# A change to a kernel

A Trainium2 kernel in raw Bass. Each change is traced through the code before it is run; then its result is given, and at the end why.

## The inputs

From the reference program:

~~~python
kernel_name = 'mk_audio_tower_d1_tok_audfeat512_r4_428c8b'
~~~

The reference program's inputs, by name, type and shape:

~~~text
x: float32 [16, 512, 128]
L0_tok_W0: float32 [128, 1024]
L0_tok_b0: float32 [128]
L0_tok_pos0: float32 [1, 127, 128]
L0_tok_W1: float32 [128, 2048]
L0_tok_b1: float32 [128]
L0_tok_pos1: float32 [1, 63, 128]
L0_tok_W2: float32 [128, 4096]
L0_tok_b2: float32 [128]
L0_tok_pos2: float32 [1, 31, 128]
L0_tok_scale_emb: float32 [3, 128]
L0_attn_w_qkv: float32 [384, 128]
L0_attn_w_agg: float32 [128, 128]
L0_attn_b_agg: float32 [128]
L0_ffn_expert_weights: float32 [1024, 2]
L0_ffn_expert_indices: int32 [1024, 2]
L0_ffn_w1: float32 [8, 128, 512]
L0_ffn_w2: float32 [8, 512, 128]
~~~

## The kernel

This version passes the check below. Parts that the changes do not touch are left out, as marked.

~~~python
from contextlib import ExitStack
import concourse.bass as bass
from concourse import mybir
F32 = mybir.dt.float32
F32R = mybir.dt.float32r
I32 = mybir.dt.int32
U32 = mybir.dt.uint32
ALU = mybir.AluOpType
ACT = mybir.ActivationFunctionType
AX_X = mybir.AxisListType.X
P = 128
BATCH, CTX = 16, 512
PATCHES = (8, 16, 32)
N_SCALE = tuple((CTX - p) // (p // 2) + 1 for p in PATCHES)
N_AT = (0, N_SCALE[0], N_SCALE[0] + N_SCALE[1])
N = sum(N_SCALE)
N0, N1 = P, N - P
NE = N + 1
TAPS = sum(PATCHES)
TAP_AT = (0, PATCHES[0], PATCHES[0] + PATCHES[1])
R4 = 4
GROUP = 4
HEADS, DH = 8, 16
HALF = HEADS // 2
EPS = 1e-5
T_FFN, TOP_K, EXPERTS, FFN = 1024, 2, 8, 512
TJ = T_FFN // P
COLS = TJ * TOP_K
# ... lines 29 to 37 stand in the diff
        def sb(name, shape, dt=F32):
            return ctx.enter_context(nc.sbuf_tensor(name, shape, dt))
        def sem(name):
            return ctx.enter_context(nc.semaphore(name))
        x_sb = sb("x_sb", [P, BATCH, R4, CTX // R4])
        wt_sb = sb("wt_sb", [P, TAPS, P])
        pos_sb = sb("pos_sb", [P, N])
        bias_sb = sb("bias_sb", [P, 6])
        comb = sb("comb", [P, N])
        wqkv_sb = sb("wqkv_sb", [P, 3 * P])
        wagg_sb = sb("wagg_sb", [P, P])
        bagg_sb = sb("bagg_sb", [P, P])
        c_sb = sb("c_sb", [P, C_END])
        sel_r = sb("sel_r", [P, 4, 4, P], F32R)
        ident_r = sb("ident_r", [P, P], F32R)
# ... lines 53 to 60 left out
        eps_t = sb("eps_t", [P, TJ])
        mhalf_t = sb("mhalf_t", [P, TJ])
        z_sb = sb("z_sb", [P, 2, P])
        zT = sb("zT", [P, N])
        qk_hi = sb("qk_hi", [P, 2, NE], F32R)
        qk_lo = sb("qk_lo", [P, 2, NE], F32R)
        v_aug = sb("v_aug", [P, 2, 2, HEADS, 32])
        q_st = sb("q_st", [P, HALF, NE], F32R)
        k_st = sb("k_st", [P, HALF, NE], F32R)
        nmax = sb("nmax", [P, 2, HALF, P], F32R)
        probs = sb("probs", [P, 2, 2, 2, 2, NE])
# ... lines 72 to 75 left out
        h1 = sb("h1", [P, 2, 2, P])
        w1_sb = sb("w1_sb", [P, EXPERTS, FFN])
        w2_sb = sb("w2_sb", [P, EXPERTS, FC, P])
        ew_sb = sb("ew_sb", [P, TJ, TOP_K])
        ei_sb = sb("ei_sb", [P, TJ, TOP_K], I32)
        ei_f = sb("ei_f", [P, COLS])
        onehot = sb("onehot", [P, COLS, EXPERTS])
        before = sb("before", [P, COLS + 1, EXPERTS])
# ... lines 84 to 91 left out
        slot_u = sb("slot_u", [P, COLS], U32)
# ... lines 93 to 96 left out
        h1m = sb("h1m", [P, TJ, P])
        stats2 = sb("stats2", [P, TJ, 6])
        mv2 = sb("mv2", [P, TJ, 2])
# ... lines 100 to 110 stand in the diff
        m_ps = ctx.enter_context(nc.psum_tensor("m_ps", [P, 2, 512], F32))
        z_dram = nc.dram_tensor("z_slots", (N_TILES * P, P), F32, kind="Internal").ap()
# ... lines 113 to 121 stand in the diff
        consts_r = sem("consts_r")
        comb_step, comb_ready = sem("comb_step"), sem("comb_ready")
        tok_done, hT_ready = sem("tok_done"), sem("hT_ready")
        h_turned, h_ready = sem("h_turned"), sem("h_ready")
        stats_ready, mv_ready = sem("stats_ready"), sem("mv_ready")
# ... lines 127 to 130 left out
        stacked, q_st_ready, k_st_ready = sem("stacked"), sem("q_st_ready"), sem("k_st_ready")
        s1_done, max_ready = sem("s1_done"), sem("max_ready")
        max_placed, q_shifted = sem("max_placed"), sem("q_shifted")
        s2_done, probs_ready = sem("s2_done"), sem("probs_ready")
# ... lines 135 to 137 left out
        agg_done, h1_ready = sem("agg_done"), sem("h1_ready")
        stored, h1_free = sem("stored"), sem("h1_free")
        route = sem("route")
        onehot_ready, counted = sem("onehot_ready"), sem("counted")
        routed = sem("routed")
# ... lines 143 to 156 stand in the diff
        def _(sp):
# ... lines 158 to 175 stand in the diff
            sp.dma_start(w1_sb[:], w1.rearrange("e h f -> h e f")).then_inc(w1_in, 16)
            sp.dma_start(w2_sb[:], w2.rearrange("e (c p) d -> p e c d", p=P)).then_inc(w2_in, 16)
            sp.wait_ge(zero_set, 1)
# ... lines 179 to 215 stand in the diff
        def _(pool):
            g = nc.gpsimd
            g.memset(zero[:], 0.0).then_inc(zero_set, 1)
# ... lines 219 to 227 left out
            def stage1(b, par):
                pool.wait_ge(mv_ready, b * 2 + 2)
                g.tensor_tensor(var_eps[:], mv[:, :, 1], eps_t[:, 0:2], ALU.add).then_inc(eps_added, 1)
                pool.wait_ge(eps_added, b + 1)
                g.tensor_tensor(rstd[:], var_eps[:], mhalf_t[:, 0:2], ALU.pow).then_inc(rstd_ready, 1)
                pool.wait_ge(h_ready, b + 1)
# ... lines 234 to 261 stand in the diff
            def stage1_head(b, first=False):
                if not first:
                    act.wait_ge(hb_ready, b)
                act.wait_ge(h_turned, b + 1)
                s.copy(h_sb[:], m_ps[:, 0, 0:2 * P].rearrange("p (t d) -> p t d", t=2)).then_inc(h_ready, 1)
            def stage1_zT(b):
                act.wait_ge(z_turned, b + 1)
                s.copy(zT[:], m_ps[:, 1, 0:N]).then_inc(zT_ready, 1)
            def stage1_hi(b):
                act.wait_ge(qk_done, b + 1)
                s.copy(qk_hi[:, :, 0:N], m_ps[:, 0, 0:2 * N].rearrange("p (w n) -> p w n", w=2)).then_inc(hi_ready, 1)
            def stage1_v(b, par):
# ... lines 274 to 352 stand in the diff
                            ALU.is_equal).then_inc(onehot_ready, 1)
            link(v.memset(before[:, 0, :], 0.0))
            dve.wait_ge(counted, 2)
# ... lines 356 to 372 left out
            link(v.tensor_copy(slot_u[:], slot_f[:]))
            link(v.tensor_tensor(te_t[:], end_e[:].unsqueeze(1).to_broadcast([P, N_TILES, EXPERTS]),
                                 c_sb[:, C_TILE:C_TILE + N_TILES * EXPERTS].rearrange("p (i e) -> p i e", e=EXPERTS),
# ... lines 376 to 381 stand in the diff
                                         tok_ps[:, 1, 0:GROUP * N_SCALE[1]],
                                         tok_ps[:, 1, GROUP * N_SCALE[1]:GROUP * (N_SCALE[1] + N_SCALE[2])])):
                    a, n = N_AT[i], N_SCALE[i]
# ... lines 385 to 387 left out
            def stage1_stats(b):
# ... lines 389 to 395 left out
            def stage1_z(b):
                dve.wait_ge(rstd_ready, b + 1)
                for t in range(2):
                    v.tensor_scalar(z_sb[:, t, :], h_sb[:, t, :], mv[:, t, 0:1], rstd[:, t:t + 1],
                                    ALU.subtract, ALU.mult).then_inc(z_ready, 1)
            def stage1_lo(b):
                dve.wait_ge(hi_ready, b + 1)
                v.tensor_tensor(qk_lo[:, :, 0:N], m_ps[:, 0, 0:2 * N].rearrange("p (w n) -> p w n", w=2),
                                qk_hi[:, :, 0:N].bitcast(F32), ALU.subtract).then_inc(lo_ready, 1)
            def stage1_max(b, t):
                n = TILE_N[t]
                for f in range(2):
                    dve.wait_ge(s1_done, b * 4 + (2 * t + f + 1))
# ... lines 409 to 418 stand in the diff
                    n = TILE_N[t]
                    o = m_ps[0:n, 1, 256 * t:256 * (t + 1)].rearrange("p (h e) -> p h e", e=32)
                    v.reciprocal(rden[0:n, t, :], o[:, :, DH]).then_inc(rden_ready, 1)
                dve.wait_ge(rden_ready, b * 2 + 2)
                for t in range(2):
                    n = TILE_N[t]
                    o = m_ps[0:n, 1, 256 * t:256 * (t + 1)].rearrange("p (h e) -> p h e", e=32)
                    v.tensor_tensor(o_sb[0:n, t, :].rearrange("p (h d) -> p h d", d=DH), o[:, :, 0:DH],
                                    rden[0:n, t, :].unsqueeze(2).to_broadcast([n, HEADS, DH]),
                                    ALU.mult).then_inc(o_ready, 1)
            def stage2_h1(b, par):
                dve.wait_ge(agg_done, b + 1)
                dve.wait_ge(hb_ready, b + 1)
# ... lines 432 to 510 stand in the diff
                for c in range(lo, hi):
                    i = 0 if c < TAP_AT[1] else 1 if c < TAP_AT[2] else 2
                    t = c - TAP_AT[i]
# ... lines 514 to 521 left out
            def h_turn(b, j, g=None):
                if g is not None:
                    pe.wait_ge(hT_ready, g * 3 + 3)
                pe.transpose(m_ps[:, 0, 0:P], hT[:, j, 0:N0], ident)
                pe.transpose(m_ps[0:N1, 0, P:2 * P], hT[:, j, N0:N], ident).then_inc(h_turned, 1)
            def z_turn(b):
                pe.wait_ge(z_ready, b * 2 + 2)
                pe.transpose(m_ps[:, 1, 0:N0], z_sb[:, 0, :], ident)
                pe.transpose(m_ps[:, 1, N0:N], z_sb[0:N1, 1, :], ident[0:N1, 0:N1]).then_inc(z_turned, 1)
            def project(b):
                pe.wait_ge(zT_ready, b + 1)
                for w in range(2):
                    mm = pe.matmul(m_ps[:, 0, w * N:(w + 1) * N], wqkv_sb[:, w * P:(w + 1) * P], zT[:],
                                   start=True, stop=True)
                mm.then_inc(qk_done, 1)
                pe.matmul(m_ps[:, 1, 0:P], zT[:, 0:N0], wqkv_sb[:, 2 * P:3 * P], start=True, stop=True)
                pe.matmul(m_ps[0:N1, 1, P:2 * P], zT[:, N0:N], wqkv_sb[:, 2 * P:3 * P],
# ... lines 539 to 549 stand in the diff
                for jj in range(2):
                    for r in range(2):
                        j = 2 * f + jj
                        mm = pe.matmul(s_ps[0:n, 2 * f + r, jj * NE:(jj + 1) * NE],
# ... lines 554 to 584 stand in the diff
                    pe.wait_ge(lo_ready, b + 2)
                for r in range(2):
                    for t in range(2):
                        n = TILE_N[t]
                        for j in range(HALF):
                            mm = pe.matmul(m_ps[32 * j:32 * j + 32, 0, r * N:(r + 1) * N],
# ... lines 591 to 602 left out
            def on_turn(b):
                pe.wait_ge(o_ready, b * 2 + 2)
                pe.transpose(m_ps[:, 0, 0:N0], o_sb[:, 0, :], ident)
                pe.transpose(m_ps[:, 0, N0:N], o_sb[0:N1, 1, :], ident[0:N1, 0:N1]).then_inc(on_turned, 1)
            def aggregate(b):
                pe.wait_ge(oT_ready, b + 1)
                pe.matmul(m_ps[:, 1, 0:P], o_T[:, 0:N0], wagg_sb[:], start=True, stop=True)
# ... lines 610 to 626 stand in the diff
            pe.wait_ge(small_in, 16 * 5)
            project(0)
# ... lines 629 to 688 stand in the diff
                pe.matmul(s_ps[:, par, :], zsT[:, par, :], w1_sb[:, bass.ds(e, 1), :].rearrange("p a f -> p (a f)"),
                          start=True, stop=True).then_inc(hid_done, 1)
            def hid_turn(i, par):
                pe.wait_ge(hid_ready, i + 1)
                for c in range(FC):
                    mm = pe.transpose(s_ps[:, 2 + par, c * P:(c + 1) * P], hid[:, par, c * P:(c + 1) * P], ident)
                mm.then_inc(hid_turned, 1)
            def down(i, par):
                e = pe.value_load(te_i[0:1, bass.ds(i, 1)], min_val=0, max_val=EXPERTS - 1)
                pe.wait_ge(hidT_ready, i + 1)
                for c in range(FC):
                    mm = pe.matmul(m_ps[:, 1, 0:P], hidT[:, par, c, :],
# ... lines 701 to 709 stand in the diff
                if more_h:
                    hid_turn(i + 1, 1 - par)
                if more_z:
# ... lines 713 to 730 stand in the diff
    sel = np.zeros((P, 4, HALF, P), np.float32)
    for r in range(2):
        for j in range(HALF):
            for d in range(DH):
                src = (HALF * r + j) * DH + d
# ... lines 736 to 776 left out
~~~

## The check

Each version is built for the chip and then run in the instruction-level simulator with its race detector on. The run must end, and the outputs must be finite and agree with the reference within bounds. A version can fail by a data race, a semaphore race, a deadlock, NaN or inf, wrong values, a read of memory that it has not written, or a refusal by the build. The simulator fills memory that was never written with NaN and refuses most reads of bytes that still belong to an earlier tile.

## Change 1, to the kernel above

~~~diff
--- before.py
+++ after.py
@@ -29,9 +29,16 @@
 FC = FFN // P
 N_TILES = T_FFN * TOP_K // P + EXPERTS - 1
 TILE_N = (N0, N1)
-C_IDENT, C_SEL, C_TRI, C_ONES, C_IOTA, C_THR, C_LT, C_TILE, C_KONE, C_END = (
-    0, P, P + 16 * P, P + 17 * P, P + 18 * P, P + 19 * P, P + 20 * P, P + 20 * P + 64,
-    P + 20 * P + 64 + N_TILES * EXPERTS, P + 20 * P + 64 + N_TILES * EXPERTS + 1)
+RING = 4
+ROUNDS = (N_TILES - 3) // RING
+assert ROUNDS * RING + 3 == N_TILES
+G_PREP, G_LAST = BATCH // GROUP - 2, BATCH // GROUP - 1
+FFN_BATCHES = -(-T_FFN // N)
+WT_PARTS = ((0, 8), (8, 24), (24, 40), (40, 56))
+C_IDENT, C_TRI, C_ONES, C_IOTA, C_THR, C_LT, C_TILE = 0, P, 2 * P, 3 * P, 4 * P, 5 * P, 5 * P + 64
+C_KONE = C_TILE + N_TILES * EXPERTS
+C_SEL = C_KONE + 1
+C_END = C_SEL + 16 * P
 MAX_ROW = 48
 def build(nc, x, wt, pos, bias, wqkv, wagg, bagg, consts, ew, ei, w1, w2, out):
     with ExitStack() as ctx:
@@ -100,11 +107,11 @@
         var_eps2 = sb("var_eps2", [P, TJ])
         rstd2 = sb("rstd2", [P, TJ])
         z2 = sb("z2", [P, TJ, P])
-        zs = sb("zs", [P, 2, P])
+        zs = sb("zs", [P, RING, P])
         zsT = sb("zsT", [P, 2, P])
         hid = sb("hid", [P, 2, FFN])
         hidT = sb("hidT", [P, 2, FC, P])
-        y_sb = sb("y_sb", [P, 2, P])
+        y_sb = sb("y_sb", [P, RING, P])
         g_sb = sb("g_sb", [P, COLS, P])
         tok_ps = ctx.enter_context(nc.psum_tensor("tok_ps", [P, 2, 512], F32))
         s_ps = ctx.enter_context(nc.psum_tensor("s_ps", [P, 4, 512], F32))
@@ -113,9 +120,10 @@
         y_dram = nc.dram_tensor("y_slots", (N_TILES * P, P), F32, kind="Internal").ap()
         ident = c_sb[:, C_IDENT:C_IDENT + P]
         out_rows = out.rearrange("b n d -> (b n) d")
-        consts_in, small_in, idx_in = sem("consts_in"), sem("small_in"), sem("idx_in")
+        consts_in, sel_in, small_in = sem("consts_in"), sem("sel_in"), sem("small_in")
+        idx_in, ew_in = sem("idx_in"), sem("ew_in")
         x_in = [sem(f"x_in{g}") for g in range(BATCH // GROUP)]
-        wt_in = [sem(f"wt_in{s}") for s in range(3)]
+        wt_in = [sem(f"wt_in{s}") for s in range(len(WT_PARTS))]
         w1_in, w2_in = sem("w1_in"), sem("w2_in")
         zero_set, z_cleared = sem("zero_set"), sem("z_cleared")
         pads_set, psum_set = sem("pads_set"), sem("psum_set")
@@ -143,14 +151,14 @@
         h1m_in, stats2_ready, mv2_ready = sem("h1m_in"), sem("stats2_ready"), sem("mv2_ready")
         eps2_added, rstd2_ready, z2_ready = sem("eps2_added"), sem("rstd2_ready"), sem("z2_ready")
         scattered = sem("scattered")
-        zs_in = [sem("zs_in0"), sem("zs_in1")]
+        zs_in = [sem(f"zs_in{i}") for i in range(RING)]
         zs_turned, zsT_ready = sem("zs_turned"), sem("zsT_ready")
         hid_done, hid_ready = sem("hid_done"), sem("hid_ready")
         hid_turned, hidT_ready = sem("hid_turned"), sem("hidT_ready")
         y_done, y_ready = sem("y_done"), sem("y_ready")
-        y_out = [sem("y_out0"), sem("y_out1")]
-        gathered = sem("gathered")
-        combine = sem("combine")
+        y_out = [sem(f"y_out{i}") for i in range(RING)]
+        gathered = [sem(f"gathered{i}") for i in range(COLS // 4)]
+        combined = sem("combined")
         final_out = sem("final_out")
         block = ctx.enter_context(nc.Block())
         @block.sync
@@ -158,18 +166,14 @@
             def load_x(g):
                 gs = slice(GROUP * g, GROUP * (g + 1))
                 sp.dma_start(x_sb[:, gs], x[:, gs]).then_inc(x_in[g], 16)
-            def load_wt(s):
-                ts = slice(TAP_AT[s], TAP_AT[s] + PATCHES[s])
-                sp.dma_start(wt_sb[:, ts], wt[:, ts]).then_inc(wt_in[s], 16)
+            def load_wt(n):
+                lo, hi = WT_PARTS[n]
+                sp.dma_start(wt_sb[:, lo:hi], wt[:, lo:hi]).then_inc(wt_in[n], 16)
             load_wt(0)
             load_x(0)
-            sp.dma_start(c_sb[:], consts).then_inc(consts_in, 16)
             load_wt(1)
             load_wt(2)
-            for dst, src in ((pos_sb, pos), (bias_sb, bias), (wqkv_sb, wqkv), (wagg_sb, wagg), (bagg_sb, bagg)):
-                sp.dma_start(dst[:], src).then_inc(small_in, 16)
-            sp.dma_start(ei_sb[:], ei.rearrange("(j p) k -> p j k", p=P)).then_inc(idx_in, 16)
-            sp.dma_start(ew_sb[:], ew.rearrange("(j p) k -> p j k", p=P)).then_inc(idx_in, 16)
+            load_wt(3)
             load_x(1)
             load_x(2)
             load_x(3)
@@ -179,37 +183,41 @@
             sp.dma_start(z_dram.rearrange("(i p) d -> p i d", p=P),
                          zero[:].unsqueeze(1).to_broadcast([P, N_TILES, P])).then_inc(z_cleared, 16)
             def store_h1(b, par):
+                to = out[b] if isinstance(b, int) else out[bass.ds(b, 1)].squeeze(0)
                 sp.wait_ge(h1_ready, b + 1)
-                sp.dma_start(out[bass.ds(b, 1), 0:N0, :].squeeze(0) if not isinstance(b, int) else out[b, 0:N0, :],
-                             h1[:, par, 0, :]).then_inc(stored, 16)
-                sp.dma_start(out[bass.ds(b, 1), N0:N, :].squeeze(0) if not isinstance(b, int) else out[b, N0:N, :],
-                             h1[0:N1, par, 1, :]).then_inc(stored, 16)
+                sp.dma_start(to[0:N0, :], h1[:, par, 0, :]).then_inc(stored, 16)
+                sp.dma_start(to[N0:N, :], h1[0:N1, par, 1, :]).then_inc(stored, 16)
                 sp.wait_ge(stored, b * 32 + 32)
                 sp.sem_inc(h1_free, 1)
-            with sp.Fori(0, BATCH // 2) as i:
+            with sp.Fori(0, G_PREP * GROUP // 2) as i:
                 for par in range(2):
                     store_h1(i * 2 + par, par)
+            sp.wait_ge(stored, 32 * FFN_BATCHES)
             sp.dma_start(h1m[:], out_rows[0:T_FFN].rearrange("(j p) d -> p j d", p=P)).then_inc(h1m_in, 16)
+            def load_zs(i, slot):
+                sp.dma_start(zs[:, slot, :], z_dram[bass.ds(i * P, P), :]).then_inc(zs_in[slot], 16)
+            def store_y(i, slot):
+                sp.wait_ge(y_ready, i + 1)
+                sp.dma_start(y_dram[bass.ds(i * P, P), :], y_sb[:, slot, :]).then_inc(y_out[slot], 16)
+            for b in range(G_PREP * GROUP, G_LAST * GROUP - 1):
+                store_h1(b, b % 2)
             sp.wait_ge(scattered, 16 * COLS)
-            def load_zs(i, par):
-                sp.dma_start(zs[:, par, :], z_dram[bass.ds(i * P, P), :]).then_inc(zs_in[par], 16)
-            def store_y(i, par):
-                sp.wait_ge(y_ready, i + 1)
-                sp.dma_start(y_dram[bass.ds(i * P, P), :], y_sb[:, par, :]).then_inc(y_out[par], 16)
-            load_zs(0, 0)
-            load_zs(1, 1)
-            def step(i, par, more):
-                if more:
+            for i in range(RING):
+                load_zs(i, i)
+            store_h1(G_LAST * GROUP - 1, 1)
+            with sp.Fori(0, ROUNDS - 1) as k:
+                for slot in range(RING):
+                    sp.wait_ge(zs_turned, k * RING + (slot + 1))
+                    load_zs(k * RING + (slot + RING), slot)
+                    store_y(k * RING + slot, slot)
+            for i in range((ROUNDS - 1) * RING, N_TILES):
+                if i + RING < N_TILES:
                     sp.wait_ge(zs_turned, i + 1)
-                    load_zs(i + 2, par)
-                store_y(i, par)
-            with sp.Fori(0, (N_TILES - 3) // 2) as k:
-                for par in range(2):
-                    step(k * 2 + par, par, True)
-            step(N_TILES - 3, (N_TILES - 3) % 2, True)
-            step(N_TILES - 2, (N_TILES - 2) % 2, False)
-            step(N_TILES - 1, (N_TILES - 1) % 2, False)
-            sp.wait_ge(combine, COLS)
+                    load_zs(i + RING, i % RING)
+                store_y(i, i % RING)
+            for b in range(G_LAST * GROUP, BATCH):
+                store_h1(b, b % 2)
+            sp.wait_ge(combined, COLS)
             sp.dma_start(out_rows[0:T_FFN].rearrange("(j p) d -> p j d", p=P), h1m[:]).then_inc(final_out, 16)
             sp.wait_ge(final_out, 16)
         @block.gpsimd
@@ -234,28 +242,36 @@
                 g.tensor_tensor(hb[:, par], h_sb[:], bagg_sb[:].unsqueeze(1).to_broadcast([P, 2, P]),
                                 ALU.add).then_inc(hb_ready, 1)
             pool.wait_ge(small_in, 16 * 5)
-            with pool.Fori(0, BATCH // 2) as i:
+            with pool.Fori(0, G_PREP * GROUP // 2) as i:
                 for par in range(2):
                     stage1(i * 2 + par, par)
-            pool.wait_ge(mv2_ready, TJ)
-            g.tensor_tensor(var_eps2[:], mv2[:, :, 1], eps_t[:], ALU.add).then_inc(eps2_added, 1)
-            pool.wait_ge(eps2_added, 1)
-            g.tensor_tensor(rstd2[:], var_eps2[:], mhalf_t[:], ALU.pow).then_inc(rstd2_ready, 1)
-            pool.wait_ge(routed, 1)
-            pool.wait_ge(z_cleared, 16)
-            for j in range(TJ):
-                pool.wait_ge(z2_ready, j + 1)
-                for k in range(TOP_K):
-                    c = j * TOP_K + k
-                    g.indirect_dma_start(
-                        z_dram, bass.IndirectOffsetOnAxis(ap=slot_u[:, c:c + 1], axis=0),
-                        z2[:, j, :], None).then_inc(scattered, 16)
-            for par in range(2):
-                pool.wait_ge(y_out[par], 16 * ((N_TILES + 1 - par) // 2))
-            for c in range(COLS):
+            def scatter(c):
+                pool.wait_ge(z2_ready, c // TOP_K + 1)
+                g.indirect_dma_start(
+                    z_dram, bass.IndirectOffsetOnAxis(ap=slot_u[:, c:c + 1], axis=0),
+                    z2[:, c // TOP_K, :], None).then_inc(scattered, 16)
+            def gather(c):
                 g.indirect_dma_start(
                     g_sb[:, c, :], None, y_dram,
-                    bass.IndirectOffsetOnAxis(ap=slot_u[:, c:c + 1], axis=0)).then_inc(gathered, 16)
+                    bass.IndirectOffsetOnAxis(ap=slot_u[:, c:c + 1], axis=0)).then_inc(gathered[c // 4], 16)
+            for b in range(G_PREP * GROUP, BATCH):
+                stage1(b, b % 2)
+                if b == G_PREP * GROUP + 1:
+                    pool.wait_ge(mv2_ready, TJ)
+                    g.tensor_tensor(var_eps2[:], mv2[:, :, 1], eps_t[:], ALU.add).then_inc(eps2_added, 1)
+                    pool.wait_ge(eps2_added, 1)
+                    g.tensor_tensor(rstd2[:], var_eps2[:], mhalf_t[:], ALU.pow).then_inc(rstd2_ready, 1)
+                    pool.wait_ge(routed, 1)
+                    pool.wait_ge(z_cleared, 16)
+                if b in (G_PREP * GROUP + 2, G_PREP * GROUP + 3):
+                    for c in range(COLS // 2):
+                        scatter(c + COLS // 2 * (b % 2))
+                if b == G_LAST * GROUP + 1:
+                    for slot in range(RING):
+                        pool.wait_ge(y_out[slot], 16 * len(range(slot, N_TILES, RING)))
+                if b in (G_LAST * GROUP + 1, G_LAST * GROUP + 2):
+                    for c in range(COLS // 2):
+                        gather(c + COLS // 2 * ((b + 1) % 2))
         @block.scalar
         def _(act):
             s = nc.scalar
@@ -274,79 +290,91 @@
                 act.wait_ge(v_done, b + 1)
                 s.copy(v_aug[:, par, :, :, 0:DH],
                        m_ps[:, 1, 0:2 * P].rearrange("p (t h d) -> p t h d", t=2, h=HEADS)).then_inc(v_ready, 1)
-            def stage1_stack(b):
-                act.wait_ge(stacked, b * 2 + 1)
-                s.copy(q_st[:].rearrange("p (a j) n -> p a (j n)", a=2), s_ps[:, 0:2, 0:2 * NE]).then_inc(q_st_ready, 1)
-                act.wait_ge(stacked, b * 2 + 2)
-                s.activation(k_st[:].rearrange("p (a j) n -> p a (j n)", a=2), s_ps[:, 2:4, 0:2 * NE],
-                             ACT.Identity, bias=c_sb[:, C_KONE:C_KONE + 1]).then_inc(k_st_ready, 1)
-            def exps(b, t):
+            def stage1_k(b):
                 for f in range(2):
-                    act.wait_ge(s2_done, b * 4 + (2 * t + f + 1))
-                    n = TILE_N[t]
-                    s.activation(probs[0:n, t, f].rearrange("p r j n -> p r (j n)"),
-                                 s_ps[0:n, 2 * f:2 * f + 2, 0:2 * NE], ACT.Exp,
-                                 scale=DH ** -0.5).then_inc(probs_ready, 1)
+                    act.wait_ge(stacked, b * 2 + (f + 1))
+                    s.activation(k_st[:, 2 * f:2 * f + 2, :].rearrange("p j n -> p (j n)"),
+                                 s_ps[:, 2 * f + 1, 0:2 * NE], ACT.Identity,
+                                 bias=c_sb[:, C_KONE:C_KONE + 1]).then_inc(k_st_ready, 1)
+            def exps(b, t, f):
+                n = TILE_N[t]
+                act.wait_ge(s2_done, b * 4 + (2 * t + f + 1))
+                s.activation(probs[0:n, t, f].rearrange("p r j n -> p r (j n)"),
+                             s_ps[0:n, 2 * f:2 * f + 2, 0:2 * NE], ACT.Exp,
+                             scale=DH ** -0.5).then_inc(probs_ready, 1)
             def stage2_oraw(b):
                 act.wait_ge(pv_done, b + 1)
                 s.copy(o_raw[:], m_ps[:, 0, 0:2 * N].rearrange("p (r n) -> p r n", r=2)).then_inc(o_raw_ready, 1)
             def stage2_oT(b):
                 act.wait_ge(on_turned, b + 1)
                 s.copy(o_T[:], m_ps[:, 0, 0:N]).then_inc(oT_ready, 1)
-            def stage1(b, par):
-                stage1_head(b, True)
-                stage1_zT(b)
-                stage1_hi(b)
-                stage1_v(b, par)
-                stage1_stack(b)
-            def slot(b, par):
-                stage1_head(b + 1)
-                stage1_zT(b + 1)
-                exps(b, 0)
-                stage1_hi(b + 1)
-                exps(b, 1)
+            def slot(b, par, j):
+                if j < GROUP - 1:
+                    stage1_head(b + 1)
+                exps(b, 0, 0)
+                exps(b, 0, 1)
+                if j < GROUP - 1:
+                    stage1_zT(b + 1)
+                    exps(b, 1, 0)
+                    stage1_hi(b + 1)
+                    exps(b, 1, 1)
+                else:
+                    stage1_head(b + 1)
+                    exps(b, 1, 0)
+                    exps(b, 1, 1)
+                    stage1_zT(b + 1)
+                    stage1_hi(b + 1)
+                stage1_k(b + 1)
                 stage1_v(b + 1, 1 - par)
                 stage2_oraw(b)
-                stage1_stack(b + 1)
                 stage2_oT(b)
-            act.wait_ge(pads_set, 2)
-            act.wait_ge(consts_in, 16)
-            stage1(0, 0)
-            with act.Fori(0, BATCH // GROUP - 1) as g:
-                for j in range(GROUP):
-                    slot(g * GROUP + j, j % 2)
-            for b in range(BATCH - GROUP, BATCH - 1):
-                slot(b, b % 2)
-            exps(BATCH - 1, 0)
-            exps(BATCH - 1, 1)
-            stage2_oraw(BATCH - 1)
-            stage2_oT(BATCH - 1)
             def gelu(i, par):
                 act.wait_ge(hid_done, i + 1)
                 s.activation(hid[:, par, :], s_ps[:, par, :], ACT.Gelu).then_inc(hid_ready, 1)
-            with act.Fori(0, N_TILES // 2) as k:
-                for par in range(2):
-                    gelu(k * 2 + par, par)
-            gelu(N_TILES - 1, (N_TILES - 1) % 2)
+            act.dma_start(ei_sb[:], ei.rearrange("(j p) k -> p j k", p=P)).then_inc(idx_in, 16)
+            act.dma_start(c_sb[:, 0:C_SEL], consts[:, 0:C_SEL]).then_inc(consts_in, 16)
+            for dst, src in ((pos_sb, pos), (bias_sb, bias), (wqkv_sb, wqkv), (wagg_sb, wagg), (bagg_sb, bagg)):
+                act.dma_start(dst[:], src).then_inc(small_in, 16)
+            act.dma_start(c_sb[:, C_SEL:C_END], consts[:, C_SEL:C_END]).then_inc(sel_in, 16)
+            act.dma_start(ew_sb[:], ew.rearrange("(j p) k -> p j k", p=P)).then_inc(ew_in, 16)
+            act.wait_ge(pads_set, 2)
+            act.wait_ge(consts_in, 16)
+            stage1_head(0, True)
+            stage1_zT(0)
+            stage1_hi(0)
+            stage1_k(0)
+            stage1_v(0, 0)
+            with act.Fori(0, G_PREP) as g:
+                for j in range(GROUP):
+                    slot(g * GROUP + j, j % 2, j)
+            for j in range(GROUP):
+                slot(G_PREP * GROUP + j, j % 2, j)
+            for i in range(RING):
+                gelu(i, i % 2)
+            with act.Fori(1, ROUNDS) as k:
+                for i in range(RING):
+                    gelu(k * RING + i, i % 2)
+            for i in range(ROUNDS * RING, N_TILES):
+                gelu(i, i % 2)
+            for j in range(GROUP - 1):
+                slot(G_LAST * GROUP + j, j % 2, j)
+            for t in range(2):
+                for f in range(2):
+                    exps(BATCH - 1, t, f)
+            stage2_oraw(BATCH - 1)
+            stage2_oT(BATCH - 1)
         @block.vector
         def _(dve):
             v = nc.vector
             v.memset(m_ps[:], 0.0).then_inc(psum_set, 1)
             dve.wait_ge(consts_in, 16)
             v.tensor_copy(ident_r[:], ident).then_inc(consts_r, 1)
-            v.tensor_copy(sel_r[:].rearrange("p a j m -> p (a j m)"),
-                          c_sb[:, C_SEL:C_SEL + 16 * P]).then_inc(consts_r, 1)
-            dve.wait_ge(small_in, 16 * 5)
-            for i in range(3):
-                v.tensor_scalar(comb[:, N_AT[i]:N_AT[i] + N_SCALE[i]], pos_sb[:, N_AT[i]:N_AT[i] + N_SCALE[i]],
-                                bias_sb[:, i:i + 1], bias_sb[:, 3 + i:4 + i], ALU.add, ALU.add).then_inc(comb_ready, 1)
-            dve.wait_ge(comb_ready, 3)
             steps = [0]
             def link(ins):
                 steps[0] += 1
                 ins.then_inc(route, 1)
                 dve.wait_ge(route, steps[0])
-            dve.wait_ge(idx_in, 32)
+            dve.wait_ge(idx_in, 16)
             link(v.tensor_copy(ei_f[:], ei_sb[:].rearrange("p j k -> p (j k)")))
             v.tensor_tensor(onehot[:], ei_f[:].unsqueeze(2).to_broadcast([P, COLS, EXPERTS]),
                             c_sb[:, C_IOTA:C_IOTA + P].rearrange("p (c e) -> p c e", e=EXPERTS),
@@ -376,6 +404,14 @@
                                  ALU.is_le))
             link(v.tensor_reduce(te_f[:], te_t[:], AX_X, ALU.add))
             v.tensor_scalar(te_i[:], te_f[:], float(EXPERTS - 1), None, ALU.min).then_inc(routed, 1)
+            dve.wait_ge(sel_in, 16)
+            v.tensor_copy(sel_r[:].rearrange("p a j m -> p (a j m)"),
+                          c_sb[:, C_SEL:C_SEL + 16 * P]).then_inc(consts_r, 1)
+            dve.wait_ge(small_in, 16 * 5)
+            for i in range(3):
+                v.tensor_scalar(comb[:, N_AT[i]:N_AT[i] + N_SCALE[i]], pos_sb[:, N_AT[i]:N_AT[i] + N_SCALE[i]],
+                                bias_sb[:, i:i + 1], bias_sb[:, 3 + i:4 + i], ALU.add, ALU.add).then_inc(comb_ready, 1)
+            dve.wait_ge(comb_ready, 3)
             def hT_evac(g):
                 dve.wait_ge(tok_done, g * 3 + 3)
                 for i, src in enumerate((tok_ps[:, 0, 0:GROUP * N_SCALE[0]],
@@ -409,10 +445,16 @@
                     dst = nmax[0:n, t, 2 * f:2 * f + 2, :].rearrange("p j (r m) -> p r j m", r=2)[:, :, :, MAX_ROW]
                     src = s_ps[0:n, 2 * f:2 * f + 2, 0:2 * NE].rearrange("p r (j n) -> p r j n", j=2)[:, :, :, 0:N]
                     v.tensor_reduce(dst, src, AX_X, ALU.max, negate=True).then_inc(max_ready, 1)
+            def stage1_q(b):
+                for f in range(2):
+                    dve.wait_ge(stacked, b * 2 + (f + 1))
+                    v.tensor_copy(q_st[:, 2 * f:2 * f + 2, :].rearrange("p j n -> p (j n)"),
+                                  s_ps[:, 2 * f, 0:2 * NE]).then_inc(q_st_ready, 1)
             def stage2_shift(b):
-                dve.wait_ge(max_placed, b + 1)
-                qv = q_st[:].rearrange("p (a j) n -> p a (j n)", a=2)
-                v.tensor_tensor(qv, s_ps[:, 0:2, 0:2 * NE], qv.bitcast(F32), ALU.add).then_inc(q_shifted, 1)
+                for f in range(2):
+                    dve.wait_ge(max_placed, b * 2 + (f + 1))
+                    qv = q_st[:, 2 * f:2 * f + 2, :].rearrange("p j n -> p (j n)")
+                    v.tensor_tensor(qv, s_ps[:, 2 * f, 0:2 * NE], qv.bitcast(F32), ALU.add).then_inc(q_shifted, 1)
             def stage2_norm(b):
                 dve.wait_ge(o_turned, b + 1)
                 for t in range(2):
@@ -432,79 +474,93 @@
                 dve.wait_ge(h1_free, b + 1)
                 v.tensor_tensor(h1[:, par], m_ps[:, 1, 0:2 * P].rearrange("p (t d) -> p t d", t=2),
                                 hb[:, par], ALU.add).then_inc(h1_ready, 1)
-            def stage1(b):
-                stage1_stats(b)
-                stage1_z(b)
-                stage1_lo(b)
-                stage1_max(b, 0)
-                stage1_max(b, 1)
-            def slot(b, par, j, g=None):
-                if j == GROUP - 1 and g is not None:
-                    hT_evac(g + 1)
-                stage1_stats(b + 1)
-                stage2_shift(b)
+            def slot(b, par, j, g=None, extra=None):
+                if j == GROUP - 1:
+                    if g is not None:
+                        hT_evac(g + 1)
+                    stage2_shift(b)
+                    stage1_stats(b + 1)
+                else:
+                    stage1_stats(b + 1)
+                    stage2_shift(b)
                 stage1_z(b + 1)
                 stage1_lo(b + 1)
+                stage1_q(b + 1)
+                stage1_max(b + 1, 0)
                 stage2_norm(b)
-                stage1_max(b + 1, 0)
                 stage1_max(b + 1, 1)
+                if extra is not None:
+                    extra(j)
                 stage2_h1(b, par)
-            hT_evac(0)
-            stage1(0)
-            with dve.Fori(0, BATCH // GROUP - 1) as g:
-                for j in range(GROUP):
-                    slot(g * GROUP + j, j % 2, j, g)
-            for b in range(BATCH - GROUP, BATCH - 1):
-                slot(b, b % 2, 0)
-            stage2_shift(BATCH - 1)
-            stage2_norm(BATCH - 1)
-            stage2_h1(BATCH - 1, 1)
-            dve.wait_ge(h1m_in, 16)
-            for j in range(TJ):
-                v.bn_stats(stats2[:, j, :], h1m[:, j, :]).then_inc(stats2_ready, 1)
-            for j in range(TJ):
-                dve.wait_ge(stats2_ready, j + 1)
-                v.bn_aggr(mv2[:, j, :], stats2[:, j, :]).then_inc(mv2_ready, 1)
-            dve.wait_ge(rstd2_ready, 1)
-            for j in range(TJ):
-                v.tensor_scalar(z2[:, j, :], h1m[:, j, :], mv2[:, j, 0:1], rstd2[:, j:j + 1],
-                                ALU.subtract, ALU.mult).then_inc(z2_ready, 1)
+            def prepare(j):
+                if j == 0:
+                    dve.wait_ge(h1m_in, 16)
+                    for i in range(TJ):
+                        v.bn_stats(stats2[:, i, :], h1m[:, i, :]).then_inc(stats2_ready, 1)
+                    for i in range(TJ):
+                        dve.wait_ge(stats2_ready, i + 1)
+                        v.bn_aggr(mv2[:, i, :], stats2[:, i, :]).then_inc(mv2_ready, 1)
+                if j == 1:
+                    dve.wait_ge(rstd2_ready, 1)
+                    for i in range(TJ):
+                        v.tensor_scalar(z2[:, i, :], h1m[:, i, :], mv2[:, i, 0:1], rstd2[:, i:i + 1],
+                                        ALU.subtract, ALU.mult).then_inc(z2_ready, 1)
+            def combine(cols):
+                for c in cols:
+                    i, k = c // TOP_K, c % TOP_K
+                    dve.wait_ge(gathered[c // 4], 64)
+                    dve.wait_ge(ew_in, 16)
+                    if k:
+                        dve.wait_ge(combined, c)
+                    v.scalar_tensor_tensor(out=h1m[:, i, :], in0=g_sb[:, c, :], scalar=ew_sb[:, i, k:k + 1],
+                                           in1=h1m[:, i, :], op0=ALU.mult, op1=ALU.add).then_inc(combined, 1)
             def zsT_evac(i, par):
                 dve.wait_ge(zs_turned, i + 1)
                 v.tensor_copy(zsT[:, par, :], m_ps[:, 0, 0:P]).then_inc(zsT_ready, 1)
             def hidT_evac(i, par):
                 dve.wait_ge(hid_turned, i + 1)
                 v.tensor_copy(hidT[:, par].rearrange("p c s -> p (c s)"), s_ps[:, 2 + par, :]).then_inc(hidT_ready, 1)
-            def y_evac(i, par, old=True):
+            def y_evac(i, slot, rounds=None):
                 dve.wait_ge(y_done, i + 1)
-                if old:
-                    dve.wait_ge(y_out[par], (i - par) * 8)
-                v.tensor_copy(y_sb[:, par, :], m_ps[:, 1, 0:P]).then_inc(y_ready, 1)
-            def step(i, par, more_z, more_h, old=True):
+                if rounds is not None:
+                    dve.wait_ge(y_out[slot], rounds * 16)
+                v.tensor_copy(y_sb[:, slot, :], m_ps[:, 1, 0:P]).then_inc(y_ready, 1)
+            def step(i, slot, more_z, more_h, rounds):
+                par = slot % 2
                 if more_z:
                     zsT_evac(i + 2, par)
-                y_evac(i, par, old)
+                y_evac(i, slot, rounds)
                 if more_h:
                     hidT_evac(i + 1, 1 - par)
+            hT_evac(0)
+            stage1_stats(0)
+            stage1_z(0)
+            stage1_lo(0)
+            stage1_q(0)
+            stage1_max(0, 0)
+            stage1_max(0, 1)
+            with dve.Fori(0, G_PREP) as g:
+                for j in range(GROUP):
+                    slot(g * GROUP + j, j % 2, j, g)
+            for j in range(GROUP):
+                slot(G_PREP * GROUP + j, j % 2, j, G_PREP, prepare)
             zsT_evac(0, 0)
             zsT_evac(1, 1)
             hidT_evac(0, 0)
-            step(0, 0, True, True, False)
-            step(1, 1, True, True, False)
-            with dve.Fori(1, (N_TILES - 3) // 2) as k:
-                for par in range(2):
-                    step(k * 2 + par, par, True, True)
-            step(N_TILES - 3, (N_TILES - 3) % 2, True, True)
-            step(N_TILES - 2, (N_TILES - 2) % 2, False, True)
-            step(N_TILES - 1, (N_TILES - 1) % 2, False, False)
-            dve.wait_ge(gathered, 16 * COLS)
-            for k in range(TOP_K):
-                if k:
-                    dve.wait_ge(combine, TJ)
-                for j in range(TJ):
-                    v.scalar_tensor_tensor(out=h1m[:, j, :], in0=g_sb[:, j * TOP_K + k, :],
-                                           scalar=ew_sb[:, j, k:k + 1], in1=h1m[:, j, :],
-                                           op0=ALU.mult, op1=ALU.add).then_inc(combine, 1)
+            for i in range(RING):
+                step(i, i, True, True, None)
+            with dve.Fori(1, ROUNDS) as k:
+                for i in range(RING):
+                    step(k * RING + i, i, True, True, k)
+            for i in range(ROUNDS * RING, N_TILES):
+                step(i, i % RING, i + 2 < N_TILES, i + 1 < N_TILES, i // RING)
+            for j in range(GROUP - 1):
+                slot(G_LAST * GROUP + j, j % 2, j)
+            stage2_shift(BATCH - 1)
+            combine(range(0, COLS // 2))
+            stage2_norm(BATCH - 1)
+            combine(range(COLS // 2, COLS))
+            stage2_h1(BATCH - 1, 1)
         @block.tensor
         def _(pe):
             def tok(g, lo, hi):
@@ -539,11 +595,13 @@
                           start=True, stop=True).then_inc(v_done, 1)
             def stack(b):
                 pe.wait_ge(lo_ready, b + 1)
-                for w in range(2):
-                    for j in range(HALF):
-                        dst = s_ps[:, 2 * w + j // 2, (j % 2) * NE:(j % 2 + 1) * NE]
-                        pe.matmul(dst, sel_r[:, 2 * w, j, :], qk_hi[:, w, :], start=True, stop=False)
-                        mm = pe.matmul(dst, sel_r[:, 2 * w + 1, j, :], qk_lo[:, w, :], start=False, stop=True)
+                for f in range(2):
+                    for w in range(2):
+                        for jj in range(2):
+                            j = 2 * f + jj
+                            dst = s_ps[:, 2 * f + w, jj * NE:(jj + 1) * NE]
+                            pe.matmul(dst, sel_r[:, 2 * w, j, :], qk_hi[:, w, :], start=True, stop=False)
+                            mm = pe.matmul(dst, sel_r[:, 2 * w + 1, j, :], qk_lo[:, w, :], start=False, stop=True)
                     mm.then_inc(stacked, 1)
             def scores(a, bb, t, f, done):
                 n = TILE_N[t]
@@ -554,31 +612,29 @@
                                        a[64 * r:64 * r + 64, j, P * t:P * t + n], bb[64 * r:64 * r + 64, j, :],
                                        start=True, stop=True)
                 mm.then_inc(done, 1)
-            def s1(b, t):
-                for f in range(2):
-                    if t == 0 and f == 0:
-                        pe.wait_ge(q_st_ready, b + 1)
-                        pe.wait_ge(k_st_ready, b + 1)
-                    if t == 1:
-                        pe.wait_ge(max_ready, b * 4 + f + 1)
-                    scores(q_st, k_st, t, f, s1_done)
-            def place_max(b):
-                pe.wait_ge(max_ready, b * 4 + 4)
-                for j in range(HALF):
+            def s1(b, t, f):
+                if t == 0:
+                    pe.wait_ge(q_st_ready, b * 2 + (f + 1))
+                    pe.wait_ge(k_st_ready, b * 2 + (f + 1))
+                else:
+                    pe.wait_ge(max_ready, b * 4 + (f + 1))
+                scores(q_st, k_st, t, f, s1_done)
+            def place_max(b, f):
+                pe.wait_ge(max_ready, b * 4 + (3 + f))
+                for jj in range(2):
                     for t in range(2):
                         n = TILE_N[t]
                         w = P if t == 0 else NE - P
-                        o = (j % 2) * NE + P * t
-                        mm = pe.matmul(s_ps[:, j // 2, o:o + w], nmax[0:n, t, j, :], ident_r[0:n, 0:w],
+                        o = jj * NE + P * t
+                        mm = pe.matmul(s_ps[:, 2 * f, o:o + w], nmax[0:n, t, 2 * f + jj, :], ident_r[0:n, 0:w],
                                        start=True, stop=True)
                 mm.then_inc(max_placed, 1)
-            def s2(b, t):
-                for f in range(2):
-                    if t == 0 and f == 0:
-                        pe.wait_ge(q_shifted, b + 1)
-                    if t == 1:
-                        pe.wait_ge(probs_ready, b * 4 + f + 1)
-                    scores(k_st, q_st, t, f, s2_done)
+            def s2(b, t, f):
+                if t == 0:
+                    pe.wait_ge(q_shifted, b * 2 + (f + 1))
+                else:
+                    pe.wait_ge(probs_ready, b * 4 + (f + 1))
+                scores(k_st, q_st, t, f, s2_done)
             def pv(b, par, last=False):
                 pe.wait_ge(probs_ready, b * 4 + 4)
                 if not last:
@@ -610,17 +666,16 @@
                 pe.matmul(m_ps[0:N1, 1, P:2 * P], o_T[:, N0:N], wagg_sb[:], start=True,
                           stop=True).then_inc(agg_done, 1)
             pe.wait_ge(x_in[0], 16)
-            pe.wait_ge(wt_in[0], 16)
-            tok(0, 0, TAP_AT[1])
-            pe.wait_ge(consts_in, 16)
-            pe.wait_ge(onehot_ready, 1)
-            oh = onehot[:].rearrange("p c e -> p (c e)")
-            pe.matmul(s_ps[:, 0, 0:P], c_sb[:, C_TRI:C_TRI + P], oh, start=True, stop=True).then_inc(counted, 1)
-            pe.matmul(s_ps[:, 1, 0:P], c_sb[:, C_ONES:C_ONES + P], oh, start=True, stop=True).then_inc(counted, 1)
-            pe.wait_ge(wt_in[1], 16)
-            tok(0, TAP_AT[1], TAP_AT[2])
-            pe.wait_ge(wt_in[2], 16)
-            tok(0, TAP_AT[2], TAPS)
+            for n, (lo, hi) in enumerate(WT_PARTS):
+                pe.wait_ge(wt_in[n], 16)
+                tok(0, lo, hi)
+                if n == 0:
+                    pe.wait_ge(consts_in, 16)
+                    pe.wait_ge(onehot_ready, 1)
+                    oh = onehot[:].rearrange("p c e -> p (c e)")
+                    for bank, c in enumerate((C_TRI, C_ONES)):
+                        pe.matmul(s_ps[:, bank, 0:P], c_sb[:, c:c + P], oh, start=True,
+                                  stop=True).then_inc(counted, 1)
             pe.wait_ge(psum_set, 1)
             h_turn(0, 0, 0)
             z_turn(0)
@@ -629,60 +684,69 @@
             pe.wait_ge(consts_r, 2)
             pe.wait_ge(routed, 1)
             stack(0)
-            s1(0, 0)
-            s1(0, 1)
+            for t in range(2):
+                for f in range(2):
+                    s1(0, t, f)
             for q in x_in[1:]:
                 pe.wait_ge(q, 16)
-            SHARE = (0, 16, 32, 48, TAPS)
+            def weight(c):
+                return 4 if c < TAP_AT[1] else 2 if c < TAP_AT[2] else 1
+            SHARE = (0, 7, 22, 48, TAPS)
             def slot(b, par, j, g=None):
-                chunks = list(range(SHARE[j], SHARE[j + 1])) if g is not None else []
-                k = [0]
-                def fill(n):
-                    if chunks:
-                        lo = chunks[0] + k[0]
-                        hi = min(lo + n, chunks[-1] + 1)
-                        if hi > lo:
-                            tok(g + 1, lo, hi)
-                            k[0] += hi - lo
-                m = len(chunks)
+                taps = list(range(SHARE[j], SHARE[j + 1])) if g is not None else []
+                whole = sum(weight(c) for c in taps)
+                at = [SHARE[j], 0]
+                def fill(part):
+                    lo = at[0]
+                    while at[0] < SHARE[j + 1] and taps and at[1] < part * whole:
+                        at[1] += weight(at[0])
+                        at[0] += 1
+                    if at[0] > lo:
+                        tok(g + 1, lo, at[0])
+                late = j == GROUP - 1
                 nxt = (j + 1) % GROUP
-                if j == GROUP - 1:
-                    fill(m)
-                h_turn(b + 1, nxt, g + 1 if (j == GROUP - 1 and g is not None) else None)
-                fill(m // 8)
-                place_max(b)
-                fill(m // 4)
-                z_turn(b + 1)
-                s2(b, 0)
-                project(b + 1)
-                fill(m // 8)
-                s2(b, 1)
-                fill(m // 4)
+                if late:
+                    fill(1)
+                else:
+                    h_turn(b + 1, nxt)
+                    fill(0.15)
+                place_max(b, 0)
+                place_max(b, 1)
+                fill(0.3)
+                s2(b, 0, 0)
+                s2(b, 0, 1)
+                if late:
+                    h_turn(b + 1, nxt, g + 1 if g is not None else None)
+                    s2(b, 1, 0)
+                    s2(b, 1, 1)
+                    z_turn(b + 1)
+                    project(b + 1)
+                else:
+                    z_turn(b + 1)
+                    fill(0.45)
+                    s2(b, 1, 0)
+                    project(b + 1)
+                    s2(b, 1, 1)
+                    fill(0.65)
+                stack(b + 1)
                 pv(b, par)
-                stack(b + 1)
+                s1(b + 1, 0, 0)
+                s1(b + 1, 0, 1)
                 o_turn(b)
-                fill(m // 8)
-                s1(b + 1, 0)
+                fill(0.8)
+                s1(b + 1, 1, 0)
                 on_turn(b)
-                fill(m)
-                s1(b + 1, 1)
+                s1(b + 1, 1, 1)
+                fill(1)
                 aggregate(b)
-            with pe.Fori(0, BATCH // GROUP - 1) as g:
+            with pe.Fori(0, G_PREP) as g:
                 for j in range(GROUP):
                     slot(g * GROUP + j, j % 2, j, g)
-            for j in range(GROUP - 1):
-                slot(BATCH - GROUP + j, j % 2, j)
-            b = BATCH - 1
-            place_max(b)
-            s2(b, 0)
-            s2(b, 1)
-            pv(b, 1, last=True)
-            o_turn(b)
-            on_turn(b)
-            aggregate(b)
-            def zs_turn(i, par, n_in):
-                pe.wait_ge(zs_in[par], n_in)
-                pe.transpose(m_ps[:, 0, 0:P], zs[:, par, :], ident).then_inc(zs_turned, 1)
+            for j in range(GROUP):
+                slot(G_PREP * GROUP + j, j % 2, j, G_PREP)
+            def zs_turn(i, slot, loads):
+                pe.wait_ge(zs_in[slot], loads * 16)
+                pe.transpose(m_ps[:, 0, 0:P], zs[:, slot, :], ident).then_inc(zs_turned, 1)
             def hidden(i, par):
                 e = pe.value_load(te_i[0:1, bass.ds(i, 1)], min_val=0, max_val=EXPERTS - 1)
                 pe.wait_ge(zsT_ready, i + 1)
@@ -701,9 +765,10 @@
                                    w2_sb[:, bass.ds(e, 1), c, :].rearrange("p a d -> p (a d)"),
                                    start=(c == 0), stop=(c == FC - 1))
                 mm.then_inc(y_done, 1)
-            def step(i, par, more_z, more_h, prev=True):
+            def step(i, slot, rounds, more_z, more_h, prev=True):
+                par = slot % 2
                 if more_z:
-                    zs_turn(i + 2, par, (i - par) * 8 + 32)
+                    zs_turn(i + 2, (slot + 2) % RING, rounds + (1 if slot < 2 else 2))
                 if prev:
                     pe.wait_ge(y_ready, i)
                 down(i, par)
@@ -713,18 +778,34 @@
                     hidden(i + 2, par)
             pe.wait_ge(w1_in, 16)
             pe.wait_ge(w2_in, 16)
-            pe.wait_ge(h1_ready, BATCH)
-            zs_turn(0, 0, 16)
+            pe.wait_ge(max_ready, 4 * (G_LAST * GROUP + 1))
+            zs_turn(0, 0, 1)
             hidden(0, 0)
-            zs_turn(1, 1, 16)
+            pe.wait_ge(zsT_ready, 1)
+            zs_turn(1, 1, 1)
             hid_turn(0, 0)
             hidden(1, 1)
-            with pe.Fori(0, (N_TILES - 3) // 2) as k:
-                for par in range(2):
-                    step(k * 2 + par, par, True, True)
-            step(N_TILES - 3, (N_TILES - 3) % 2, True, True)
-            step(N_TILES - 2, (N_TILES - 2) % 2, False, True)
-            step(N_TILES - 1, (N_TILES - 1) % 2, False, False)
+            pe.wait_ge(h1_ready, G_LAST * GROUP)
+            step(0, 0, 0, True, True, False)
+            for i in range(1, RING):
+                step(i, i, 0, True, True)
+            with pe.Fori(1, ROUNDS) as k:
+                for i in range(RING):
+                    step(k * RING + i, i, k, True, True)
+            for i in range(ROUNDS * RING, N_TILES):
+                step(i, i % RING, i // RING, i + 2 < N_TILES, i + 1 < N_TILES)
+            for j in range(GROUP - 1):
+                slot(G_LAST * GROUP + j, j % 2, j)
+            b = BATCH - 1
+            place_max(b, 0)
+            place_max(b, 1)
+            for t in range(2):
+                for f in range(2):
+                    s2(b, t, f)
+            pv(b, 1, last=True)
+            o_turn(b)
+            on_turn(b)
+            aggregate(b)
 def constants(np):
     c = np.zeros((P, C_END), np.float32)
     c[:, C_IDENT:C_IDENT + P] = np.eye(P)
~~~

### Trace

1. Hunks in order.
- Constants: RING=4, ROUNDS, G_PREP, G_LAST, FFN_BATCHES, WT_PARTS; C_SEL moves to the end of c_sb.
- Buffers: zs and y_sb go from 2 to 4 slots. zs_in and y_out become four semaphores each, gathered becomes four, and sel_in, ew_in and combined are added.
- SP: small loads move to the ACT queue; the FFN traffic sits between h1 stores 8-10, 11 and 12-15.
- Pool: scatters sit after stage1(10) and (11), gathers after stage1(13) and (14).
- ACT: stage1_stack becomes stage1_k (bank 2f+1); exps are issued per (t,f); hi and zT are interleaved with them; gelu comes before the last group.
- DVE: stage1_q copies bank 2f, shift is per f, and prepare, combine and the FFN move.
- PE: stack is ordered by f into banks 2f+w; s1, s2 and place_max are per f; stack(b+1) moves before pv(b); FFN comes before group 3.

2. Constants. N_SCALE = 127, 63, 31, so N=221, N1=93, NE=222. N_TILES = 16+7 = 23 and ROUNDS = 20//4 = 5, with 5*4+3 = 23. G_PREP=2, G_LAST=3, FFN_BATCHES = ceil(1024/221) = 5. WT_PARTS covers 0..56 = TAPS. C_TILE = 704, C_KONE = 704+184 = 888, C_SEL = 889, C_END = 2937. The two loads 0:C_SEL and C_SEL:C_END cover c_sb. sel_r is copied after `dve.wait_ge(sel_in, 16)`, and ident_r after consts_in. PE waits consts_r 2 before stack(0). These agree.

3. Is the ring right? PE step i=4k+slot turns tile i+2 and waits `loads * 16` with k+1 for slot<2 and k+2 otherwise. Tile 6 (i=4, slot 0, rounds 1) is in slot 2, load number 2, wait 32: right. Tile 5 (i=3, slot 3, rounds 0) is in slot 1, load 2: right. SP reloads tile i+4 after zs_turned i+1, and the last reload is i=18, giving tile 22. y_evac(k*4+i) waits y_out[i] >= 16k, which is all the earlier stores of that slot, so only one is in flight per semaphore. The Pool waits of 96, 96, 96, 80 match 6, 6, 6, 5 stores.

4. Does SP or Pool stall in a circle? The h1m load needs stored 160, with 256 reached after eight stores. DVE prepare(0) in slot 8 needs it, and h1_ready 8 comes from slot 7. Pool after stage1(9) waits mv2_ready 8, produced in slot 8, and then gives rstd2 for prepare(1) in slot 9. Scatters 0-7 need z2 from slot 9, and 8-15 follow stage1(11). SP reaches `scattered` 256 after h1 stores 8-10, none of which need the scatter. store 11 waits h1_ready 12 from slot 11. Gathers come after stage1(13), which belongs to DVE slot 12, after the FFN. No cycle appears. The initial h1_free increment stands in left-out lines.

5. Combine. Column c waits gathered[c//4] >= 64, the full count of its four gathers, and for k=1 waits combined >= c, so the earlier add to h1m[:, i] is done. The final store waits combined 16. That holds.

6. place_max(b,0) writes bank 0 after max_ready 4b+3, the (t=1,f=0) reduction; banks 0 and 1 then have no reader left. place_max(b,1) writes bank 2 after 4b+4. Shift f reads bank 2f after max_placed 2b+f+1, and s2(b,0,f) waits q_shifted 2b+f+1 before overwriting banks 2f and 2f+1. s2(b,1,f) waits probs_ready 4b+f+1, so exps(b,0,f) has finished with the banks. All counts fit.

7. Now stack(b+1). Before the change PE ran `pv(b, par)` and then `stack(b + 1)`. pv begins with `pe.wait_ge(probs_ready, b * 4 + 4)`, which covered every exp read of s_ps. The new order is s2(b,1,0), project(b+1), s2(b,1,1), fill(0.65), `stack(b + 1)`, `pv(b, par)`. The only wait printed in stack is `pe.wait_ge(lo_ready, b + 1)`, which for this call is lo_ready >= b+2. Does it stand in for probs_ready 4b+4?

8. Follow it for b=0, j=0. DVE stage1_lo(1) waits hi_ready 2. ACT runs, in order, head(1), exps(0,0,0), exps(0,0,1), zT(1), `exps(b, 1, 0)`, `stage1_hi(b + 1)`, `exps(b, 1, 1)`. So hi_ready 2 comes after exps(0,1,0) on the strictly FIFO ACT queue, and exps(0,1,1) is issued after it. lo_ready 2 therefore says nothing about exps(0,1,1).

9. The banks: exps(0,1,1) reads `s_ps[0:n, 2 * f:2 * f + 2, 0:2 * NE]` with f=1, banks 2 and 3, partitions 0:93. It starts after s2_done 4, set by PE's s2(0,1,1). PE then issues stack(1): f=0 fills banks 0 and 1 with 8 matmuls, and f=1 writes banks 2 and 3, columns 0:444, all 128 partitions. Is there another wait on PE? s2(0,1,1) waits probs_ready 2 only; fill calls tok, which writes tok_ps, and its inner lines are left out. project waits zT_ready 2, from before exps(0,1,0). probs_ready 4 is first waited in pv(0), which follows stack(1). Nothing printed orders the ACT read against the PE write.

10. Is the f=0 half safe? Banks 0 and 1 were last read by exps(0,1,0), ahead of hi(1) on ACT, reached through hi_ready and lo_ready. That half is ordered, which suggests the interleave was sized for f=0 only.

11. Late slots (j=3): ACT does exps(b,1,0), exps(b,1,1), then zT and hi. There lo_ready b+2 does follow both exps, so stack is ordered. The open pair occurs for j=0, 1, 2, starting in the first slot.

12. The Trainium skill's PSUM page says ScalarE reading and TensorE writing one bank × quadrant at once raises a collision with wrong data, and asks for a semaphore guard by bank. Here the same bytes are touched too: a write after a read with no semaphore path between.

13. Remaining places. pv(b) after stack uses m_ps bank 0, whose readers hi and lo are covered by lo_ready. s1(b+1,0,f) waits q_st_ready and k_st_ready 2(b+1)+f+1, so banks 2f and 2f+1 are drained. FFN entry waits max_ready 52 = 4*13, the maxima of batch 12, so s_ps is free. h1_ready 12 protects m_ps bank 1 before down(0).

14. Weighing: ring, semaphore counts and queue order close. The pair exps(b,1,1) against stack(b+1) with f=1 on s_ps banks 2 and 3 is unordered on every non-late slot and is met first at b=0. The forecast is a data race report there, before any value could be compared.

Verdict before the run: it fails with a data race (chance of passing: 6 in 100).

### Result

The version failed with a data race.

~~~text
PsumBankConflict: PSUM bank conflict (core 0): PE WRITE(s_ps) and the earlier Activation READ(s_ps) both use PSUM bank 4, partitions 0-31, and nothing orders them: the earlier instruction is Activation instruction #22 and engine PE is only synchronized with Activation instructions through #21.
Prior Instruction I-544 : ACT Activation wait:S[s2_done]>=R[Activation_tmp_541] out=[dt.float32@probs_set+2664:[[3552, 93], [1, 888]]] in=[dt.float32@s_ps_set+1024:[[2048, 93], [512, 2], [1, 444]], 0, 0.25, 0] func=ActivationFunctionType.Exp  update:S[probs_ready]++1
Current Instruction I-1988 :  PE Matmult out=[dt.float32@s_ps_set+1024:[[2048, 128], [1, 222]]] in=[dt.float32r@qk_hi_set:[[444, 128], [1, 222]], dt.float32r@sel_r_set+256:[[2048, 128], [1, 128]]] start_tensor_calc=True stop_tensor_calc=False tile_size=(128, 128) tile_position=(0, 0) 
~~~

## Trying a fix

Steps 7 to 9 found it. Activation #22, I-544, is `exps(0, 1, 1)` reading partitions 0 to 92; PE I-1988 is the first f=1 matmul of `stack(1)`. PE has synchronized through #21 only. The f=1 half must wait for `probs_ready` to reach the previous batch's full count.

~~~diff
--- before.py
+++ after.py
@@ -594,7 +594,9 @@
                 pe.matmul(m_ps[0:N1, 1, P:2 * P], zT[:, N0:N], wqkv_sb[:, 2 * P:3 * P],
                           start=True, stop=True).then_inc(v_done, 1)
-            def stack(b):
+            def stack(b, prev=True):
                 pe.wait_ge(lo_ready, b + 1)
                 for f in range(2):
+                    if prev and f == 1:
+                        pe.wait_ge(probs_ready, b * 4)
                     for w in range(2):
                         for jj in range(2):
@@ -684,5 +686,5 @@
             pe.wait_ge(consts_r, 2)
             pe.wait_ge(routed, 1)
-            stack(0)
+            stack(0, False)
             for t in range(2):
                 for f in range(2):
~~~

For `stack(b + 1)` the new wait is `probs_ready` at 4b+4, so all four exps of batch b precede the writes to banks 2 and 3. The last exps needs only `s2_done`, which PE has already issued, so no circle forms, and later increments follow the wait. The f=0 half stays ordered through `lo_ready`. The remaining risk is a second fault in the moved FFN or the left-out lines, which the first slot's stop hid. Chance of passing: 80 in 100.

The patched version passed the check.

The run confirms that waiting for `probs_ready` at 4b+4 before the f=1 half of `stack(b + 1)` is enough for the check; the patched version was not run on a chip. The patch cures the fault. It gives up only the unordered overlap with `exps(b, 1, 1)`, and keeps `stack(b + 1)` ahead of `pv(b, par)`. In the late slots `lo_ready` already gave that order.

## Why change 1 failed

The Trainium skill's PSUM page gives the rule: accesses by two engines to one bank × quadrant must be ordered by a semaphore. By that page, an overlap on a chip raises a collision and corrupts reads. Before the change, `pe.wait_ge(probs_ready, b * 4 + 4)` at the head of `pv(b, par)` stood ahead of `stack(b + 1)` in PE's queue and covered every exp read of `s_ps`. Chip run: not run.

The trace in hindsight. Steps 7 to 9 decided it, and they hold; step 11 marks the slots in which the pair was open. Step 10 is borne out by the synchronization through #21, and by the pass with no new wait on the f=0 half. The recounts hold: 23 tiles, store waits 96, 96, 96, 80, `C_END` 2937, `max_ready` 52. Step 4 rested on left-out lines for the first `h1_free` increment, and step 9 on those inside `tok`. The pass of the patched version, with ring, prepare and combine unchanged, settles those doubts for the simulator only.

To carry over. When work that writes a buffer moves ahead of a block whose wait covered that buffer's readers on another engine, check that some remaining wait can pass only after the last reader has finished, for each part of the buffer and each variant of the loop body.
